# A change to a kernel

A Trainium2 kernel in Tile. Each change is traced through the code before it is run; then its result is given, and at the end why.

## The inputs

From the reference program:

~~~python
kernel_name = 'mk_seq_postln_d1_jaxref_r4_00c25b'
~~~

The reference program's inputs, by name, type and shape:

~~~text
L0_attn_hidden_states: float32 [8, 1024, 256]
L0_attn_Wq: float32 [256, 256]
L0_attn_bq: float32 [256]
L0_attn_Wk: float32 [256, 256]
L0_attn_bk: float32 [256]
L0_attn_Wv: float32 [256, 256]
L0_attn_bv: float32 [256]
L0_attn_Wo: float32 [256, 256]
L0_attn_bo: float32 [256]
L0_attn_gru_const: float32 [1, 16, 1, 1]
L0_attn_gru_W: float32 [8, 16]
L0_attn_gru_b: float32 [8]
L0_attn_rel_embed: float32 [80, 16]
L0_ffn_Wr: float32 [8, 256]
L0_ffn_W1: float32 [8, 256, 1024]
L0_ffn_b1: float32 [8, 1024]
L0_ffn_W2: float32 [8, 1024, 256]
L0_ffn_b2: float32 [8, 256]
L0_ffn_fw1: float32 [256, 1024]
L0_ffn_fb1: float32 [1024]
L0_ffn_fw2: float32 [1024, 256]
L0_ffn_fb2: float32 [256]
~~~

## The kernel

This version passes the check below. Parts that the changes do not touch are left out, as marked.

~~~python
import math
from contextlib import ExitStack
import numpy as np
import concourse.bass as bass
import concourse.tile as tile
from concourse import mybir
from concourse.masks import make_identity
from concourse._compat import with_exitstack
F32 = mybir.dt.float32
BF16 = mybir.dt.bfloat16
I32 = mybir.dt.int32
F32R = mybir.dt.float32r
AF = mybir.ActivationFunctionType
ALU = mybir.AluOpType
AX = mybir.AxisListType
PSUM = bass.MemoryType.PSUM
DRAM = bass.MemoryType.DRAM
P = 128
H, D = 16, 16
NG, HG = 4, 4
E = H * D
NE, TOP_K = 8, 2
# ... lines 23 to 36 stand in the diff
FAR_AWAY = 1 << 20
FULL, GRAN = 3, 256
def bucket_of(rel):
    rel = np.asarray(rel, np.int32)
    nb = NBUCKET // 2
    exact = nb // 2
    dist = np.abs(rel)
    large = np.log(np.maximum(dist, 1).astype(np.float32) / np.float32(exact))
    large = large / np.float32(math.log(MAX_DIST / exact)) * np.float32(nb - exact)
    large = np.minimum((np.float32(exact) + large).astype(np.int32), nb - 1)
    return (rel > 0) * nb + np.where(dist < exact, dist, large)
# ... lines 48 to 52 left out
def tile_attention_moe(
    ctx: ExitStack,
    tc: tile.TileContext,
    x: bass.AP,
    wq: bass.AP,
    wk: bass.AP,
    wv: bass.AP,
# ... lines 60 to 77 left out
):
    nc = tc.nc
    B, N, _ = x.shape
    T = B * N
    NI = N // P
    NCH = N // CH
    IPC = CH // P
    NK = E // P
    NF = FF // P
    CAP = capacity(T)
# ... lines 88 to 91 left out
    keep = ctx.enter_context(tc.tile_pool(name="keep", bufs=1))
    dram = ctx.enter_context(tc.tile_pool(name="dram", bufs=1, space=DRAM))
    xd = dram.tile([ROWS, E + META], F32, name="xd")
    yd = dram.tile([FB0 + 1, E], F32, name="yd")
    ident = keep.tile([P, P], F32, name="ident")
# ... lines 97 to 101 left out
    def layernorm(ypool, ys, outs, tag):
        n = len(ys)
        mv = ypool.tile([P, n, 2], F32, tag=f"mv{tag}", name="mv")
        for t, y in enumerate(ys):
# ... lines 106 to 109 left out
        nc.vector.tensor_scalar(rstd, mv[:, :, 1], EPS, None, ALU.add)
        rs = ypool.tile([P, n], F32, tag=f"rs{tag}", name="rs")
        nc.gpsimd.tensor_tensor(rs, rstd, neghalf[:, :n], ALU.pow)
        for t, (y, o) in enumerate(zip(ys, outs)):
            nc.vector.tensor_scalar(
                o, y, mv[:, t, 0:1], rs[:, t : t + 1], ALU.subtract, ALU.mult
            )
    with ExitStack() as at:
        cst = at.enter_context(tc.tile_pool(name="cst", bufs=1))
        perb = at.enter_context(tc.tile_pool(name="perb", bufs=2))
        once = at.enter_context(tc.tile_pool(name="once", bufs=1))
# ... lines 121 to 127 stand in the diff
        STEPS = NI * NCH
        UNITS = B * UB
# ... lines 130 to 141 stand in the diff
        nc.sync.dma_start(
            out=gb_ld.rearrange("p g o -> p (g o)"), in_=gru_b.to_broadcast([P, 8])
        )
        gw_ld = cst.tile([P, 2, 4], F32, name="gw_ld")
        nc.sync.dma_start(out=gw_ld.rearrange("p g o -> p (g o)"), in_=gru_w)
        gc_sb = cst.tile([P, H], F32, name="gc_sb")
        nc.sync.dma_start(out=gc_sb, in_=gru_c.to_broadcast([P, H]))
        wq_sb = cst.tile([P, NK, E], F32, name="wq_sb")
        wk_sb = cst.tile([P, NK, E], F32, name="wk_sb")
        bq_sb = cst.tile([P, NK], F32, name="bq_sb")
        bk_sb = cst.tile([P, NK], F32, name="bk_sb")
        for sb, src in ((wk_sb, wk), (wq_sb, wq)):
            for k in range(NK):
                nc.scalar.dma_start(
                    out=sb[:, k, :].rearrange("p (h d) -> p h d", d=D),
                    in_=src[k * P : (k + 1) * P, :].rearrange("p (h w) -> p h w", w=32)[
                        :, :, :D
                    ],
                )
        for h in range(H):
            k, r = divmod(h * D, P)
            nc.scalar.dma_start(
                out=bk_sb[r : r + D, k : k + 1],
# ... lines 165 to 173 left out
        bo_sb = cst.tile([P, E], F32, name="bo_sb")
# ... lines 175 to 185 left out
        scale = 1.0 / math.sqrt(D)
# ... lines 187 to 190 left out
        gb = cst.tile([P, 2], F32, name="gb")
# ... lines 192 to 202 left out
        anti = cst.tile([P, P], F32, name="anti")
# ... lines 204 to 208 left out
        ones = cst.tile([P, P], F32, name="ones")
        nc.gpsimd.memset(ones, 1.0)
        later = cst.tile([P, P], F32, name="later")
        nc.gpsimd.memset(later, -1.0)
        nc.gpsimd.affine_select(
            out=later, in_=later, compare_op=ALU.is_gt, fill=0.0, base=0,
            pattern=[[-1, P]], channel_multiplier=1,
        )
        sel = cst.tile([4, 4, 32], F32, name="sel")
        nc.gpsimd.memset(sel, 0.0)
        nc.gpsimd.affine_select(
            out=sel, in_=sel, compare_op=ALU.not_equal, fill=1.0, base=0,
            pattern=[[-1, 4], [0, 32]], channel_multiplier=1,
        )
        rank = cst.tile([P, NE], F32, name="rank")
        nc.gpsimd.iota(
            rank, pattern=[[-1, NE]], base=NE, channel_multiplier=0,
            allow_small_or_imprecise_dtypes=True,
        )
        number = cst.tile([P, NI], F32, name="number")
        nc.gpsimd.iota(
            number, pattern=[[P, NI]], base=0, channel_multiplier=1,
# ... lines 231 to 237 stand in the diff
        nc.vector.tensor_copy(embT, pe[:H, :NBUCKET])
        strip = work.tile([H, STRIP], F32, tag="bias", name="strip")
        buckets = bucket_of(np.arange(STRIP) - EDGE)
        cuts = [0, *(np.flatnonzero(np.diff(buckets)) + 1), STRIP]
        for lo, hi in zip(cuts[:-1], cuts[1:]):
            bk = int(buckets[lo])
            nc.vector.tensor_copy(
                strip[:, int(lo) : int(hi)],
                embT[:, bk : bk + 1].to_broadcast([H, int(hi - lo)]),
            )
        back = work.tile([H, STRIP], F32, tag="bias", name="back")
        for lo, hi in zip(cuts[:-1], cuts[1:]):
            bk = int(buckets[lo])
            nc.vector.tensor_copy(
                back[:, STRIP - int(hi) : STRIP - int(lo)],
                embT[:, bk : bk + 1].to_broadcast([H, int(hi - lo)]),
            )
        nc.sync.dma_start(out=stripd, in_=back)
        blocks = dram.tile([H, P, WIN], F32, name="blocks")
# ... lines 257 to 269 stand in the diff
        nc.gpsimd.memset(zero, 0.0)
# ... lines 271 to 276 stand in the diff
                "(p r c) -> p r c", p=P, c=E
            )
            r = flat.shape[1]
# ... lines 280 to 285 stand in the diff
        for t in QS:
            nc.gpsimd.tensor_copy(t[R_FAR:], pattern[R_FAR:R_ALL])
        for h in range(HP):
            for part in range(2):
                r = R_FAR + part * NI
                nc.sync.dma_start(out=pattern[r : r + NI, h, :], in_=kcr[:NI, :])
            nc.sync.dma_start(out=pattern[R_SHIFT:R_ALL, h, :], in_=kcr[8:9, :])
        for t in KS:
            nc.gpsimd.tensor_copy(t[R_FAR:], pattern[R_FAR:R_ALL])
        incl = [cst.tile([P, NE + 1, NI], F32, name=f"incl{i}") for i in range(2)]
# ... lines 296 to 298 left out
        at.enter_context(tc.manual_schedule())
        def clearing():
            for rows in (xd[:, :], yd[1:, :]):
                per, width = rows.shape[0] // P, rows.shape[1]
                spread = rows.rearrange("(p n) e -> p n e", p=P)
                for lo in range(0, per, 4):
                    n = min(4, per - lo)
                    nc.sync.dma_start(
                        out=spread[:, lo : lo + n, :],
                        in_=zero[:, :, :width].to_broadcast([P, n, width]),
                    )
                    yield
# ... lines 311 to 330 stand in the diff
                for tt in range(2):
                    for k in range(NK):
                        nc.tensor.matmul(
                            pg[:, tt, :],
                            xT[:, k, (t + tt) * P : (t + tt + 1) * P],
                            wg[:, k].rearrange("p h g -> p (h g)"),
                            start=(k == 0),
                            stop=(k == NK - 1),
                        )
                nc.vector.tensor_tensor(
                    z[:, t : t + 2].rearrange("p t h g -> p (t h) g"),
                    pg.rearrange("p t (h g) -> p (t h) g", g=2),
                    gb.unsqueeze(1).to_broadcast([P, 2 * H, 2]),
                    ALU.add,
# ... lines 345 to 355 stand in the diff
            g = rt.tile([P, NI, H], F32, tag="g", name="g")
            nc.vector.tensor_tensor(
                g,
                z[:, :, 1].rearrange("p (t h) -> p t h", t=NI),
                gc_sb.unsqueeze(1).to_broadcast([P, NI, H]),
                ALU.mult,
            )
            gf = g.rearrange("p t h -> p (t h)")
            nc.vector.scalar_tensor_tensor(gf, gf, 1.0, z[:, :, 0], ALU.subtract, ALU.mult)
            nc.vector.tensor_scalar(gf, gf, 2.0, None, ALU.add)
            yield
            pr = bank("pr")
            nc.tensor.matmul(pr[:, : NI * H], anti, gf, start=True, stop=True)
            me.grev = rt.tile([P, NI, H], F32, tag="grev", name="grev", bufs=2)
            nc.vector.tensor_copy(me.grev.rearrange("p t h -> p (t h)"), pr[:, : NI * H])
            yield
            for c in range(NCH):
                pt = bank("pgt")
                for i in range(IPC):
                    nc.tensor.transpose(
                        pt[:H, i * P : (i + 1) * P], g[:, c * IPC + i, :], ident
                    )
                gT = work.tile([H, CH], F32, tag="qk", name="gT")
                nc.scalar.copy(gT, pt[:H, :])
                nc.sync.dma_start(out=gd[b % 2][:, c * CH : (c + 1) * CH], in_=gT)
                fs = []
                for side, bk in enumerate(far_bk):
                    f = rt.tile([H, CH], F32, tag=("far", "x1T")[side], name="far")
                    nc.scalar.activation(
                        f, pt[:H, :], AF.Identity, scale=embT[:, bk : bk + 1]
                    )
# ... lines 387 to 404 stand in the diff
                                nc.sync.dma_start(
                                    out=fd[b % 2][i, j, :, lo:hi],
# ... lines 407 to 443 stand in the diff
            for j in range(0, NI, 2):
                pv = bank("pv")
                pvv = pv.rearrange("p (j e) -> p j e", j=2)
                for jj in range(2):
                    for k in range(NK):
                        nc.tensor.matmul(
                            pvv[:, jj, :],
                            xT[:, k, (j + jj) * P : (j + jj + 1) * P],
                            wv_sb[:, k, :],
                            start=(k == 0),
                            stop=(k == NK - 1),
                        )
                for jj in range(2):
                    nc.vector.tensor_tensor(
                        v[:, j + jj, :, 0:D],
                        pvv[:, jj, :].rearrange("p (h d) -> p h d", h=H),
                        bv_sb.rearrange("p (h d) -> p h d", h=H),
# ... lines 461 to 466 stand in the diff
                po = bank("po")
                pov = po.rearrange("p (t e) -> p t e", t=2)
                for tt in range(2):
                    for k in range(NK):
                        nc.tensor.matmul(
                            pov[:, tt, :],
# ... lines 473 to 475 left out
                            stop=(k == NK - 1),
                        )
                nc.vector.tensor_tensor(
                    xt[:, t : t + 2, :E], xt[:, t : t + 2, :E], pov, ALU.add
                )
                yield
            mv = rt.tile([P, NI, 2], F32, tag="mva", name="mva")
            for t in range(NI):
                st = rt.tile([P, 6], F32, tag="sta", name="sta")
                nc.vector.bn_stats(st, xt[:, t, :E])
                nc.vector.bn_aggr(mv[:, t, :], st)
                if t % 2:
                    yield
            rstd = rt.tile([P, NI], F32, tag="rstda", name="rstda")
# ... lines 490 to 502 left out
            for t in range(0, NI, 2):
# ... lines 504 to 510 left out
                x1T = rt.tile([P, 2, NK, P], F32, tag="x1T", name="x1T")
# ... lines 512 to 522 left out
            def small(tag, *shape):
                return rt.tile([P, *shape], F32, tag=tag, name=f"{tag}{b}")
# ... lines 525 to 539 left out
            for k in range(TOP_K):
# ... lines 541 to 545 left out
                first = small(f"first{k}", NI)
# ... lines 547 to 605 left out
            for k in range(TOP_K):
                nc.vector.tensor_tensor(oh[k], oh[k], place, ALU.mult)
                s = small(f"s{k}", NI)
                nc.vector.tensor_reduce(s, oh[k], AX.X, ALU.add)
                diff = small(f"diff{k}", NI)
                nc.vector.tensor_tensor(diff, fbrow, s, ALU.subtract)
                nc.vector.tensor_tensor(diff, diff, fell, ALU.mult)
                nc.vector.tensor_tensor(s, s, diff, ALU.add)
                nc.vector.tensor_copy(slot_i[k][:, ts], s)
                nc.vector.tensor_scalar(xt[:, :, M_PL + k], s, 1.0, None, ALU.add)
                nc.vector.tensor_tensor(top[k], top[k], both, ALU.mult)
                nc.vector.tensor_tensor(xt[:, :, M_W + k], top[k], stay, ALU.mult)
                yield
            nc.vector.tensor_tensor(xt[:, :, M_W], xt[:, :, M_W], fell, ALU.add)
            nc.vector.tensor_scalar(
                xt[:, :, M_TOK], number, float(b * N), None, ALU.add
            )
            yield
            for t in range(NI):
                col = b * NI + t
                for k in range(TOP_K):
                    nc.gpsimd.indirect_dma_start(
                        out=xd[:, :],
                        out_offset=bass.IndirectOffsetOnAxis(
                            ap=slot_i[k][:, col : col + 1], axis=0
                        ),
# ... lines 632 to 642 stand in the diff
                nc.sync.dma_start(
# ... lines 644 to 649 stand in the diff
                    in_=fd[b % 2][:, :, hp * HP : (hp + 1) * HP, :].rearrange(
# ... lines 651 to 713 stand in the diff
                for a in range(0, 6, 2):
                    dgb[a] = diagonal(0, a // 2)
# ... lines 716 to 755 stand in the diff
            )
        def stack_shift(u):
            nc.scalar.copy(QS[u % 3][R_SHIFT:R_ALL], STG[R_SHIFT:R_ALL])
# ... lines 759 to 777 stand in the diff
                    me.gb[j][:, :, off : off + hi - lo],
                    ALU.add,
                )
            pr = work.tile([P, HP, CH], F32, tag="pr", name=f"pr{u}_{j}", bufs=3)
            nc.scalar.activation(pr, sc, AF.Exp)
            me.pr = (me.pr if c else []) + [pr]
        def products(u, j, prs):
            b, hp = divmod(u, UB)
            for c in range(NCH):
                for h in range(HP):
                    r = (c * HP + h) * 32
                    nc.tensor.matmul(
                        o_acc[r : r + D + 1, :],
                        batches[b].v[:, j, hp * HP + h, :],
# ... lines 792 to 795 left out
        def finish(u, stage):
            b, hp = divmod(u, UB)
            me = units[u]
            if stage == 0:
                me.osb = work.tile([P, CH], F32, tag="osb", name=f"osb{u}", bufs=1)
                nc.scalar.copy(me.osb, o_acc)
                me.sums = rt.tile([P, 4 * CH // P], F32, tag="sums", name=f"sums{u}")
# ... lines 803 to 809 left out
            elif stage == 1:
                nc.vector.reciprocal(me.sums, me.sums)
                me.recs = rt.tile([4, CH], F32, tag="recs", name=f"recs{u}")
                for r in range(4):
                    nc.sync.dma_start(
                        out=me.recs[r : r + 1, :].rearrange("o (p n) -> o p n", p=32),
                        in_=me.sums[r * 32 : (r + 1) * 32, :],
                    )
            else:
                pb = bank("pb")
                nc.tensor.matmul(
                    pb, sel.rearrange("p h m -> p (h m)"), me.recs, start=True, stop=True
                )
                nc.vector.tensor_tensor(me.osb, me.osb, pb, ALU.mult)
                if hp == 0:
                    batches[b].oD = once.tile([P, NK, N], F32, tag="oD", name=f"oD{b}")
                oD = batches[b].oD
                k, r0 = divmod(hp * HP * D, P)
                for c in range(NCH):
                    for h in range(HP):
                        r = (c * HP + h) * 32
                        nc.sync.dma_start(
                            out=oD[r0 + h * D : r0 + (h + 1) * D, k, c * CH : (c + 1) * CH],
                            in_=me.osb[r : r + D, :],
                        )
# ... lines 835 to 841 stand in the diff
        clear = clearing()
        for u in range(2):
            for which in range(2):
# ... lines 845 to 852 stand in the diff
                stack_shift(0)
        run_out(first)
# ... lines 855 to 900 stand in the diff
            if u and s == 2:
                finish(u - 1, 1)
# ... lines 903 to 909 stand in the diff
        tok = ex.enter_context(tc.tile_pool(name="tok", bufs=4))
        hid = ex.enter_context(tc.tile_pool(name="hid", bufs=2))
        sm = ex.enter_context(tc.tile_pool(name="sm", bufs=3))
        ps_t = ex.enter_context(tc.tile_pool(name="ps_t", bufs=2, space=PSUM))
        ps_h = ex.enter_context(tc.tile_pool(name="ps_h", bufs=4, space=PSUM))
        ps_y = ex.enter_context(tc.tile_pool(name="ps_y", bufs=2, space=PSUM))
        b1_sb = wpool.tile([P, NE + 1, NF], F32, name="b1_sb", bufs=1)
        nc.sync.dma_start(out=b1_sb, in_=b1)
        place1 = wpool.tile([P, IPC], F32, name="place1", bufs=1)
        nc.gpsimd.iota(
            place1, pattern=[[P, IPC]], base=1, channel_multiplier=1,
            allow_small_or_imprecise_dtypes=True,
        )
        of = out.rearrange("b n e -> (b n) e")
        def load_rows(row, size, tag="xs", bufs=3):
            xs = tok.tile(
                [P, size // P, E + META], F32, tag=tag, name=f"xs{row}", bufs=bufs
            )
            nc.sync.dma_start(
                out=xs,
                in_=xd[row : row + size, :].rearrange("(t p) e -> p t e", p=P),
            )
            return xs
        def chunk(e, row, size, xs, w1_sb, w2_sb, b2_sb):
            n = size // P
            xsT = hid.tile([P, NK, CH], F32, tag="xsT", name=f"xsT{row}")
            for k in range(NK):
                pt = ps_t.tile([P, CH], F32, tag="pt", name=f"pt{row}_{k}")
# ... lines 938 to 945 left out
            for k in range(TOP_K):
                end = small(f"end{k}")
# ... lines 948 to 957 left out
            end = ends[0]
            if e < NE:
                end = small("end")
                nc.vector.tensor_tensor(end, ends[0], ends[1], ALU.add)
            dst = small("dst")
# ... lines 963 to 993 left out
            for f in range(NF):
# ... lines 995 to 1003 left out
                nc.scalar.activation(
                    hT[:, f, :size], ph[:, :size], AF.Gelu, bias=b1_sb[:, e, f : f + 1],
                    scale=1.0,
# ... lines 1007 to 1009 left out
                py = ps_y.tile([P, E], F32, tag="py", name=f"py{row}_{t}")
# ... lines 1011 to 1057 left out
        rest = CAP - FULL * CH
        ws = expert_weights(0)
        xs = load_rows(0, CH)
        for e in range(NE):
            count = nc.values_load(counts[0:1, e : e + 1])
            for c in range(FULL):
                if c < FULL - 1:
                    then = load_rows(e * CAP + (c + 1) * CH, CH)
                else:
                    then = load_rows(e * CAP + FULL * CH, rest, "xr", 1)
                    first = load_rows((e + 1) * CAP, CH)
# ... lines 1069 to 1082 left out
def laid_out(inputs):
# ... lines 1084 to 1103 left out
    laid = {
# ... lines 1105 to 1113 left out
        "gru_w": np.tile(i["gru_W"].T, (P // D, 1)),
# ... lines 1115 to 1127 left out
def kernel(**inputs):
# ... lines 1129 to 1133 left out
    args = [
        nc.dram_tensor(name, a.shape, mybir.dt.from_np(a.dtype), kind="ExternalInput").ap()
# ... lines 1136 to 1138 left out
    args.append(nc.dram_tensor("out_0_dram", shape, F32, kind="ExternalOutput").ap())
# ... lines 1140 to 1143 left out
~~~

## The check

Each version is built for the chip and then run in the instruction-level simulator with its race detector on. The run must end, and the outputs must be finite and agree with the reference within bounds. A version can fail by a data race, a semaphore race, a deadlock, NaN or inf, wrong values, a read of memory that it has not written, or a refusal by the build. The simulator fills memory that was never written with NaN and refuses most reads of bytes that still belong to an earlier tile. Tile gives a tile its slot at its first write; tiles of one tag take their slots in the order in which the code first writes them, while other ready work may be reordered; a deadlock over slots is found when the kernel is built. The race detector takes semaphore waits and drains, with what follows from them, as order. Queue order serves between TensorE's matmuls and transposes, except in the row-tile case below; on another engine it does not order a compute instruction's write after an earlier compute instruction's read, whatever the distance. It also counts as data races, when nothing orders them, two engines on one PSUM bank and 32-partition quadrant, reads included; two matmuls from different row tiles of one tiling mode into one bank and quadrant; and two Pool instructions in which different Q7 cores both read or both write the same 16 partitions, the cores being counted from each operand's start partition. A wait on an engine's compute instruction covers its earlier compute instructions. Most reads of SBUF or PSUM bytes last written under another tensor's name are refused, padding included.

## Change 1, to the kernel above

~~~diff
--- before.py
+++ after.py
@@ -23,14 +23,18 @@
 FF = 1024
 NBUCKET, MAX_DIST = 80, 200
 CH = 512
+REACH = 192
 NEAR = 2
 EDGE = (NEAR + 1) * P - 1
 STRIP = 2 * EDGE + 2
-WIN = (2 * NEAR + 1) * P
+WIN = P + 2 * REACH
+HALF = P // 2
+MWIN = (2 * NEAR + 1) * P - HALF
 FAR_ROW, SHIFT_ROW = D, D + 8
 R_FAR, R_SHIFT, R_ALL = 4 * D, 96, 97
 HP = 2
-LEAD = 20
+LEAD = 21
+SHIFT_AT = -(LEAD - 1) % 16
 EPS = 1e-5
 META = 5
 M_TOK, M_PL, M_W = E, E + 1, E + 3
@@ -121,7 +125,7 @@
         work = at.enter_context(tc.tile_pool(name="work", bufs=2))
         rt = at.enter_context(tc.tile_pool(name="rt", bufs=1))
         ps_s = at.enter_context(tc.tile_pool(name="ps_s", bufs=2, space=PSUM))
-        ps_m = at.enter_context(tc.tile_pool(name="ps_m", bufs=2, space=PSUM))
+        ps_m = at.enter_context(tc.tile_pool(name="ps_m", bufs=1, space=PSUM))
         ps_x = at.enter_context(tc.tile_pool(name="ps_x", bufs=1, space=PSUM))
         ps_o = at.enter_context(tc.tile_pool(name="ps_o", bufs=1, space=PSUM))
         UB = H // HP
@@ -130,12 +134,21 @@
         def bank(name):
             return ps_x.tile([P, CH], F32, tag="bank", name=name)
         def load_x(b):
-            xt = perb.tile([P, NI, E + META], F32, tag="xt", name=f"xt{b}")
+            xt = once.tile([P, NI, E + META], F32, tag="xt", name=f"xt{b}")
             nc.sync.dma_start(
                 out=xt[:, :, :E], in_=x[b].rearrange("(t p) e -> p t e", p=P)
             )
-            return xt
-        xt_first = load_x(0)
+            batches[b].xt = xt
+        def load_piece(b, n):
+            xp = work.tile([P, 2, E], F32, tag="xp", name=f"xp{b}_{n}")
+            nc.sync.dma_start(
+                out=xp,
+                in_=x[b, n * 2 * P : (n + 1) * 2 * P, :].rearrange(
+                    "(t p) e -> p t e", p=P
+                ),
+            )
+            return xp
+        first_pieces = [load_piece(0, n) for n in range(2)]
         emb = work.tile([NBUCKET, H], F32, tag="osb", name="emb", bufs=1)
         nc.sync.dma_start(out=emb, in_=rel)
         gb_ld = cst.tile([P, 2, 4], F32, name="gb_ld")
@@ -231,7 +244,7 @@
             allow_small_or_imprecise_dtypes=True,
         )
         stripd = dram.tile([H, STRIP], F32, name="stripd")
-        stripb = dram.tile([H, STRIP], BF16, name="stripb")
+        stripb = dram.tile([2, H, STRIP], BF16, name="stripb")
         pe = bank("pe")
         nc.tensor.transpose(pe[:H, :NBUCKET], emb, ident[:NBUCKET, :NBUCKET])
         embT = cst.tile([H, NBUCKET], F32, name="embT")
@@ -257,13 +270,20 @@
         sd = stripd[:, :]
         nc.sync.dma_start(
             out=blocks,
-            in_=bass.AP(sd.tensor, sd.offset + P, [[STRIP, H], [-1, P], [1, WIN]]),
+            in_=bass.AP(
+                sd.tensor, sd.offset + EDGE + 1 - REACH, [[STRIP, H], [-1, P], [1, WIN]]
+            ),
         )
-        strip16 = work.tile([H, STRIP], BF16, tag="biasb", name="strip16")
-        nc.vector.tensor_copy(strip16, strip)
-        nc.sync.dma_start(out=stripb, in_=strip16)
-        far = bucket_of(np.arange(NEAR * P + 1, N))
-        farn = bucket_of(-np.arange(NEAR * P + 1, N))
+        strip16 = work.tile([H, 2, STRIP], BF16, tag="biasb", name="strip16")
+        nc.vector.memset(strip16, 0.0)
+        nc.vector.tensor_copy(strip16[:, 0, : STRIP - HALF], strip[:, HALF:])
+        nc.vector.tensor_tensor(
+            strip16[:, 1, : STRIP - HALF], strip[:, : STRIP - HALF], strip[:, HALF:],
+            ALU.subtract,
+        )
+        nc.sync.dma_start(out=stripb.rearrange("a h u -> h a u"), in_=strip16)
+        far = bucket_of(np.arange(REACH + 1, N))
+        farn = bucket_of(-np.arange(REACH + 1, N))
         assert len(set(far)) == 1 and len(set(farn)) == 1
         far_bk = (int(farn[0]), int(far[0]))
         zero = cst.tile([P, 1, E + META], F32, name="zero")
@@ -271,6 +291,7 @@
         gd = [dram.tile([H, N], F32, name=f"gd{i}") for i in range(2)]
         qd = [dram.tile([2, E, N], F32, name=f"qd{i}") for i in range(2)]
         kd = [dram.tile([2, E, N], F32, name=f"kd{i}") for i in range(2)]
+        dd = [dram.tile([2, E, N // 2], F32, name=f"dd{i}") for i in range(2)]
         fd = [dram.tile([2, NI, H, N], F32, name=f"fd{i}") for i in range(2)]
         for t in fd:
             flat = t.rearrange("a j h n -> (a j h n)").rearrange(
@@ -280,6 +301,7 @@
             nc.sync.dma_start(out=flat, in_=zero[:, :, :E].to_broadcast([P, r, E]))
         QS = [cst.tile([R_ALL, HP, N], F32R, name=f"qs{i}") for i in range(3)]
         KS = [cst.tile([R_ALL, HP, N], F32R, name=f"ks{i}") for i in range(3)]
+        KD = [cst.tile([4 * D, HP, N // 2], F32R, name=f"ks_d{i}") for i in range(2)]
         STG = cst.tile([P, HP, N], F32, name="stage")
         pattern = STG
         nc.gpsimd.memset(pattern[R_FAR:], 0.0)
@@ -311,20 +333,24 @@
             nc.sync.dma_start(out=yd[0:1, :], in_=zero[0:1, 0, :E])
         class Batch:
             pass
-        def prologue(b, xt, me):
-            me.xt = xt
+        def prologue(b, pieces):
+            me = batches[b]
             xT = once.tile([P, NK, N], F32, tag="xT", name=f"xT{b}")
-            for k in range(NK):
-                for c in range(NCH):
-                    pt = bank("pt")
-                    for i in range(IPC):
+            for n in range(NI // 2):
+                pt = bank("pt")
+                ptv = pt.rearrange("p (k t n) -> p k t n", k=NK, t=2)
+                for k in range(NK):
+                    for t in range(2):
                         nc.tensor.transpose(
-                            pt[:, i * P : (i + 1) * P],
-                            xt[:, c * IPC + i, k * P : (k + 1) * P],
-                            ident,
+                            ptv[:, k, t, :], pieces[n][:, t, k * P : (k + 1) * P], ident
                         )
-                    nc.scalar.copy(xT[:, k, c * CH : (c + 1) * CH], pt)
-                    yield
+                nc.scalar.copy(
+                    xT[:, :, n * 2 * P : (n + 1) * 2 * P],
+                    pt.rearrange("p (k n) -> p k n", k=NK),
+                )
+                if n + 2 < NI // 2:
+                    pieces.append(load_piece(b, n + 2))
+                yield
             z = work.tile([P, NI, H, 2], F32, tag="z", name="z", bufs=1)
             for t in range(0, NI, 2):
                 pg = bank("pg")[:, : 4 * H].rearrange("p (t m) -> p t m", t=2)
@@ -345,11 +371,6 @@
                 )
                 yield
             z = z.rearrange("p t h g -> p (t h) g")
-            nc.gpsimd.tensor_tensor(
-                xt[:, :, :E], xt[:, :, :E], bo_sb.unsqueeze(1).to_broadcast([P, NI, E]),
-                ALU.add,
-            )
-            yield
             nc.scalar.activation(z, z, AF.Tanh, scale=0.5)
             yield
             nc.vector.tensor_scalar(z, z, 0.5, 0.5, ALU.mult, ALU.add)
@@ -387,18 +408,14 @@
                     fs.append(f)
                 yield
                 for side, f in enumerate(fs):
-                    parts = [
-                        work.tile([H, CH], F32, tag=f"part{i}", name="part")
-                        for i in range(2)
-                    ]
-                    nc.gpsimd.tensor_copy(parts[0].bitcast(F32R), f)
-                    nc.gpsimd.tensor_tensor(
-                        parts[1].bitcast(F32R), f, parts[0], ALU.subtract
-                    )
+                    part = work.tile([H, CH], F32, tag="part", name="part")
+                    nc.gpsimd.tensor_copy(part.bitcast(F32R), f)
+                    nc.gpsimd.tensor_tensor(f.bitcast(F32R), f, part, ALU.subtract)
+                    parts = part, f
                     for i in range(2):
                         for j in range(NI):
-                            lo, hi = ((j + NEAR + 1) * P, N) if side == 0 else (
-                                0, (j - NEAR) * P
+                            lo, hi = ((j + 1) * P + REACH, N) if side == 0 else (
+                                0, j * P - REACH
                             )
                             lo, hi = max(lo, c * CH), min(hi, (c + 1) * CH)
                             if lo < hi:
@@ -407,37 +424,49 @@
                                     in_=parts[i][:, lo - c * CH : hi - c * CH],
                                 )
                     yield
-            for m in range(NK):
+            def halves(m):
                 for w_sb, b_sb, dst in ((wk_sb, bk_sb, kd), (wq_sb, bq_sb, qd)):
                     for c in range(NCH):
                         cs = slice(c * CH, (c + 1) * CH)
+                        ms = slice(m * P, (m + 1) * P)
                         pq = bank("pq")
                         for k in range(NK):
                             nc.tensor.matmul(
-                                pq,
-                                w_sb[:, k, m * P : (m + 1) * P],
-                                xT[:, k, cs],
-                                start=(k == 0),
-                                stop=(k == NK - 1),
+                                pq, w_sb[:, k, ms], xT[:, k, cs],
+                                start=(k == 0), stop=(k == NK - 1),
                             )
                         t = work.tile([P, CH], F32, tag="qk", name="qk")
                         nc.scalar.activation(
                             t, pq, AF.Identity, bias=b_sb[:, m : m + 1], scale=1.0
                         )
-                        parts = [
-                            work.tile([P, CH], F32, tag=f"part{i}", name="part")
-                            for i in range(2)
-                        ]
-                        nc.gpsimd.tensor_copy(parts[0].bitcast(F32R), t)
-                        nc.gpsimd.tensor_tensor(
-                            parts[1].bitcast(F32R), t, parts[0], ALU.subtract
-                        )
-                        for i in range(2):
+                        if dst is kd:
+                            dif = rt.tile([P, 2, CH // 2], F32, tag="dif", name="dif")
+                            tv = t.rearrange("p (j a n) -> p j a n", a=2, n=HALF)
+                            nc.vector.tensor_tensor(
+                                dif[:, 1, :].rearrange("p (j n) -> p j n", n=HALF),
+                                tv[:, :, 0, :], tv[:, :, 1, :], ALU.subtract,
+                            )
+                            nc.vector.tensor_copy(
+                                dif[:, 0, :].bitcast(F32R), dif[:, 1, :]
+                            )
+                            nc.vector.tensor_tensor(
+                                dif[:, 1, :].bitcast(F32R), dif[:, 1, :], dif[:, 0, :],
+                                ALU.subtract,
+                            )
                             nc.sync.dma_start(
-                                out=dst[b % 2][i, m * P : (m + 1) * P, cs], in_=parts[i]
+                                out=dd[b % 2][
+                                    :, ms, c * (CH // 2) : (c + 1) * (CH // 2)
+                                ].rearrange("a r n -> r a n"),
+                                in_=dif,
                             )
-                        me.rows = m * P if c < NCH - 1 or dst is kd else (m + 1) * P
+                        part = work.tile([P, CH], F32, tag="part", name="part")
+                        nc.gpsimd.tensor_copy(part.bitcast(F32R), t)
+                        nc.gpsimd.tensor_tensor(t.bitcast(F32R), t, part, ALU.subtract)
+                        for i, half in enumerate((part, t)):
+                            nc.sync.dma_start(out=dst[b % 2][i, ms, cs], in_=half)
                         yield
+                me.rows = (m + 1) * P
+            yield from halves(0)
             v = perb.tile([P, NI, H, D + 1], F32, tag="v", name=f"v{b}")
             me.v = v
             nc.gpsimd.memset(v[:, :, :, D : D + 1], 1.0)
@@ -461,6 +490,13 @@
                         ALU.add,
                     )
                 yield
+            yield from halves(1)
+        def add_bias(b, t):
+            xt = batches[b].xt
+            nc.gpsimd.tensor_tensor(
+                xt[:, t : t + 2, :E], xt[:, t : t + 2, :E],
+                bo_sb.unsqueeze(1).to_broadcast([P, 2, E]), ALU.add,
+            )
         def epilogue(b, me):
             xt, oD = me.xt, me.oD
             for t in range(0, NI, 2):
@@ -632,11 +668,12 @@
                         in_=xt[:, t, :],
                         in_offset=None,
                     )
-                yield
+                    yield
         batches = [Batch() for _ in range(B)]
         units = [Batch() for _ in range(UNITS)]
         def load_unit(u, which):
             b, hp = divmod(u, UB)
+            assert batches[b].rows >= (hp + 1) * HP * D
             src, order = ((kd[b % 2], (0, 1, 0, 1)), (qd[b % 2], (0, 0, 1, 1)))[which]
             for r, part in enumerate(order):
                 rows = src[part, hp * HP * D : (hp + 1) * HP * D, :]
@@ -644,6 +681,12 @@
                     out=STG[r * D : (r + 1) * D, :, :],
                     in_=rows.rearrange("(h d) n -> d h n", d=D),
                 )
+                if not which:
+                    rows = dd[b % 2][part, hp * HP * D : (hp + 1) * HP * D, :]
+                    nc.sync.dma_start(
+                        out=STG[R_FAR + r * D : R_FAR + (r + 1) * D, :, : N // 2],
+                        in_=rows.rearrange("(h d) n -> d h n", d=D),
+                    )
             if which:
                 nc.sync.dma_start(
                     out=STG[R_FAR : R_FAR + 2 * NI, :, :],
@@ -651,63 +694,102 @@
                         "a j h n -> (a j) h n"
                     ),
                 )
-                biasb = work.tile([P, HP, WIN], BF16, tag="biasb", name=f"biasb{u}")
-                sd = stripb[:, :]
-                nc.sync.dma_start(
-                    out=biasb,
-                    in_=bass.AP(
-                        sd.tensor, sd.offset + hp * HP * STRIP,
-                        [[1, P], [STRIP, HP], [1, WIN]],
-                    ),
-                )
+                biasb = work.tile([P, HP * 2 * MWIN + HALF], BF16, tag="biasb", name=f"biasb{u}")
+                view = biasb[:, : HP * 2 * MWIN].rearrange(
+                    "p (h a u) -> p h a u", h=HP, a=2
+                )
+                sd = stripb[:, :, :]
+                for a in range(2):
+                    nc.sync.dma_start(
+                        out=view[:, :, a, :],
+                        in_=bass.AP(
+                            sd.tensor, sd.offset + (a * H + hp * HP) * STRIP,
+                            [[1, P], [STRIP, HP], [1, MWIN]],
+                        ),
+                    )
+                nc.gpsimd.memset(view[:HALF, :, :, :HALF], 0.0)
+                nc.gpsimd.memset(view[HALF:, :, :, MWIN - HALF :], 0.0)
                 units[u].biasb = biasb
         def stack(u, which):
             dst, n = ((KS, R_FAR), (QS, R_FAR + 2 * NI))[which]
             nc.gpsimd.tensor_copy(dst[u % 3][:n], STG[:n])
+            if not which:
+                nc.gpsimd.tensor_copy(KD[u % 2], STG[R_FAR:, :, : N // 2])
         def load_bias(u):
-            b, hp = divmod(u, UB)
+            hp = u % UB
             bias = work.tile([P, HP, WIN], F32, tag="bias", name=f"bias{u}")
             nc.sync.dma_start(
                 out=bias,
                 in_=blocks[hp * HP : (hp + 1) * HP, :, :].rearrange("h p u -> p h u"),
             )
-            gates = work.tile([P, HP, N], F32, tag="gates", name=f"gates{u}")
+            units[u].bias, units[u].gates, units[u].gb = bias, {}, {}
+        SPLIT = 3
+        def load_gates(u, which):
+            b, hp = divmod(u, UB)
+            lo, hi = (near(0)[0], near(SPLIT - 1)[1]) if which == 0 else (
+                near(SPLIT)[0], near(NI - 1)[1]
+            )
+            gates = rt.tile([P, HP, hi - lo], F32, tag=f"gates{which}", name=f"gates{u}")
             gr = gd[b % 2][:, :]
             nc.sync.dma_start(
                 out=gates,
-                in_=bass.AP(gr.tensor, gr.offset + hp * HP * N, [[0, P], [N, HP], [1, N]]),
-            )
-            units[u].bias, units[u].gates, units[u].gb = bias, gates, {}
+                in_=bass.AP(
+                    gr.tensor, gr.offset + hp * HP * N + lo, [[0, P], [N, HP], [1, hi - lo]]
+                ),
+            )
+            units[u].gates[which] = lo, gates
         def near(j):
-            return max(j - NEAR, 0) * P, min(j + NEAR + 1, NI) * P
+            return max(j * P - REACH, 0), min((j + 1) * P + REACH, N)
         def gate_biases(u, j):
             me = units[u]
             lo, hi = near(j)
-            off = lo - (j - NEAR) * P
+            off = lo - (j * P - REACH)
+            at, gates = me.gates[int(j >= SPLIT)]
             gb_ = work.tile([P, HP, WIN], F32, tag="gb", name=f"gb{u}_{j}", bufs=3)
             nc.gpsimd.tensor_tensor(
                 gb_[:, :, off : off + hi - lo],
                 me.bias[:, :, off : off + hi - lo],
-                me.gates[:, :, lo:hi],
+                gates[:, :, lo - at : hi - at],
                 ALU.mult,
             )
             me.gb[j] = gb_
         def diagonal(u, i):
             b, hp = divmod(u, UB)
             dg = work.tile([P, HP, P], BF16, tag="dgb", name=f"dgb{u}_{i}", bufs=5)
-            nc.gpsimd.tensor_tensor(
-                dg,
-                anti.unsqueeze(1).to_broadcast([P, HP, P]),
-                batches[b].grev[:, i, hp * HP : (hp + 1) * HP]
-                .unsqueeze(2)
-                .to_broadcast([P, HP, P]),
-                ALU.mult,
-            )
+            for h in range(HP):
+                n = hp * HP + h
+                nc.vector.tensor_scalar(
+                    dg[:, h, :], anti, batches[b].grev[:, i, n : n + 1], None, ALU.mult
+                )
             return dg
         dgb = {}
-        def maxima(m):
+        def half_scores(m, a):
             u, n = divmod(m, STEPS)
             i, h = divmod(n, HP)
+            me = units[u]
+            lo, hi = max(i - NEAR, 0), min(i + NEAR + 1, NI)
+            pm = ps_m.tile([P, NI, HALF], F32, tag=f"pm{a}", name=f"pm{a}")
+            if a:
+                rows, keys = R_FAR, KD[u % 2][:, h, :].rearrange("p (j n) -> p j n", n=HALF)
+            else:
+                rows = R_SHIFT
+                keys = KS[u % 3][:R_SHIFT, h, :].rearrange("p (j n) -> p j n", n=P)[:, :, HALF:]
+            nc.tensor.matmul(
+                pm, QS[u % 3][:rows, h, i * P : (i + 1) * P], keys, start=True, stop=False
+            )
+            at = (h * 2 + a) * MWIN + (lo - i + NEAR) * P
+            nc.tensor.matmul(
+                pm[:, lo:hi, :],
+                dgb[m - h][:, h, :],
+                me.biasb[:, at : at + (hi - lo) * P].rearrange("p (j n) -> p j n", n=P)[
+                    :, :, :HALF
+                ],
+                start=False,
+                stop=True,
+            )
+            return pm
+        def max_first(m):
+            u, n = divmod(m, STEPS)
             me = units[u]
             ahead = m + 6
             if m == 0:
@@ -716,40 +798,35 @@
             if ahead % 2 == 0 and ahead < UNITS * STEPS:
                 dgb[ahead] = diagonal(ahead // STEPS, ahead % STEPS // HP)
             if n == 0:
-                me.mh = rt.tile([P, HP, NI, NCH], F32, tag="mh", name=f"mh{u}", bufs=2)
-            qs, ks = QS[u % 3], KS[u % 3]
-            for kc in range(NCH):
-                lo = max(i - NEAR, kc * IPC)
-                hi = min(i + NEAR + 1, (kc + 1) * IPC)
-                pm = ps_m.tile([P, CH], F32, tag="pm", name="pm")
-                nc.tensor.matmul(
-                    pm,
-                    qs[:R_SHIFT, h, i * P : (i + 1) * P],
-                    ks[:R_SHIFT, h, kc * CH : (kc + 1) * CH],
-                    start=True,
-                    stop=(hi <= lo),
-                )
-                if hi > lo:
-                    nc.tensor.matmul(
-                        pm[:, (lo - kc * IPC) * P : (hi - kc * IPC) * P],
-                        dgb[m - h][:, h, :],
-                        me.biasb[:, h, (lo - i + NEAR) * P : (hi - i + NEAR) * P],
-                        start=False,
-                        stop=True,
-                    )
-                nc.vector.tensor_reduce(me.mh[:, h, i, kc : kc + 1], pm, AX.X, ALU.max)
-            if n == STEPS - 1:
-                me.mr = rt.tile([P, HP * NI], F32, tag="mr", name=f"mr{u}", bufs=2)
-                nc.vector.tensor_reduce(
-                    me.mr, me.mh.rearrange("p h i c -> p (h i) c"), AX.X, ALU.max,
-                    negate=True,
-                )
+                me.mh = rt.tile([P, HP, NI], F32, tag="mh", name=f"mh{u}", bufs=2)
+            me.over = rt.tile([P, CH], F32, tag="over", name="over")
+            nc.scalar.activation(
+                me.over, half_scores(m, 1).rearrange("p j n -> p (j n)"), AF.Relu
+            )
+        def max_second(m):
+            units[m // STEPS].rest = half_scores(m, 0)
+        def max_fold(m):
+            u, n = divmod(m, STEPS)
+            i, h = divmod(n, HP)
+            me = units[u]
+            nc.vector.tensor_tensor_reduce(
+                out=me.over,
+                in0=me.rest.rearrange("p j n -> p (j n)"),
+                in1=me.over,
+                scale=1.0,
+                scalar=-3.0e38,
+                op0=ALU.add,
+                op1=ALU.max,
+                accum_out=me.mh[:, h, i : i + 1],
+            )
         def shift(u):
             me = units[u]
             pmr = bank("pmr")
-            nc.tensor.transpose(pmr[: HP * NI, :P], me.mr, ident)
+            nc.tensor.transpose(
+                pmr[: HP * NI, :P], me.mh.rearrange("p h i -> p (h i)"), ident
+            )
             row = rt.tile([HP * NI, P], F32, tag="row", name=f"row{u}", bufs=2)
-            nc.scalar.copy(row, pmr[: HP * NI, :P])
+            nc.scalar.mul(row, pmr[: HP * NI, :P], -1.0)
             nc.sync.dma_start(
                 out=STG[R_SHIFT:R_ALL].rearrange("o h (i q) -> o (h i) q", q=P),
                 in_=row,
@@ -759,19 +836,22 @@
         def scores(u, j, c):
             me = units[u]
             qs, ks = QS[u % 3], KS[u % 3]
-            sc = ps_s.tile([P, HP, CH], F32, tag="sc", name=f"sc{u}_{j}")
+            me.sc = ps_s.tile([P, HP, CH], F32, tag="sc", name=f"sc{u}_{j}")
             for h in range(HP):
                 nc.tensor.matmul(
-                    sc[:, h, :],
+                    me.sc[:, h, :],
                     ks[:, h, j * P : (j + 1) * P],
                     qs[:, h, c * CH : (c + 1) * CH],
                     start=True,
                     stop=True,
                 )
+        def exps(u, j, c):
+            me = units[u]
+            sc = me.sc
             lo, hi = near(j)
             lo, hi = max(lo, c * CH), min(hi, (c + 1) * CH)
             if lo < hi:
-                off = lo - (j - NEAR) * P
+                off = lo - (j * P - REACH)
                 nc.vector.tensor_tensor(
                     sc[:, :, lo - c * CH : hi - c * CH],
                     sc[:, :, lo - c * CH : hi - c * CH],
@@ -835,7 +915,7 @@
         def run_out(gen):
             for _ in gen:
                 pass
-        first = prologue(0, xt_first, batches[0])
+        first = prologue(0, first_pieces)
         batches[0].rows = 0
         while batches[0].rows < P:
             next(first)
@@ -845,8 +925,13 @@
                 load_unit(u, which)
                 stack(u, which)
         load_bias(0)
+        for which in range(2):
+            load_gates(0, which)
         for m in range(LEAD):
-            maxima(m)
+            max_first(m)
+            max_second(m)
+            if m < LEAD - 1:
+                max_fold(m)
             next(first, None)
             if m == STEPS:
                 shift(0)
@@ -855,46 +940,68 @@
         for j in range(2):
             gate_biases(0, j)
         G = UNITS * STEPS
-        fill = iter(())
-        def chain(b):
+        fills = []
+        def end(b):
             if b:
                 yield from epilogue(b - 1, batches[b - 1])
+                yield
+                yield
+            load_x(b)
+            for _ in range(4):
+                yield
+            for t in range(0, NI, 2):
+                add_bias(b, t)
+                yield
+        def begin(b):
             if b + 1 < B:
-                xt = load_x(b + 1)
-                for _ in range(6):
-                    yield
-                yield from prologue(b + 1, xt, batches[b + 1])
+                batches[b + 1].rows = 0
+                pieces = [load_piece(b + 1, n) for n in range(2)]
+                yield
+                yield
+                yield from prologue(b + 1, pieces)
         for g in range(G + 7):
             u, s = divmod(g, STEPS)
             j, c = divmod(s, NCH)
             b, sb = divmod(g, UB * STEPS)
+            m = g + LEAD
             if g < G:
                 if sb == 8:
-                    fill = chain(b)
-                for which, at_ in enumerate((3, 7)):
+                    for f in fills:
+                        assert next(f, None) is None
+                    fills = [end(b), begin(b)]
+                for which, at_ in enumerate((1, 5)):
                     if u + 2 < UNITS:
                         if s == at_:
                             load_unit(u + 2, which)
                         if s == at_ + 3:
                             stack(u + 2, which)
-                if s == 8 and u + 1 < UNITS:
-                    load_bias(u + 1)
+                if u + 1 < UNITS:
+                    if s == 8:
+                        load_bias(u + 1)
+                    for which, at_ in enumerate((9, 12)):
+                        if s == at_:
+                            load_gates(u + 1, which)
                 scores(u, j, c)
+                if m < G:
+                    max_first(m)
+                if m <= G:
+                    max_fold(m - 1)
+                exps(u, j, c)
             if c == 0 and 0 < g <= G:
                 pu, pj = (u, j - 1) if j else (u - 1, NI - 1)
                 products(pu, pj, prs)
             if c == 1 and g < G:
                 prs = units[u].pr
             if g < G:
+                if m < G:
+                    max_second(m)
                 if c == 0:
                     gu, gj = divmod(g // 2 + 2, NI)
                     if gu < UNITS:
                         gate_biases(gu, gj)
-                if g + LEAD < G:
-                    maxima(g + LEAD)
-                if s == STEPS - LEAD % STEPS and u + 1 < UNITS:
+                if s == SHIFT_AT and u + 1 < UNITS:
                     shift(u + 1)
-                if s == STEPS - LEAD % STEPS + 2 and u + 1 < UNITS:
+                if s == SHIFT_AT + 2 and u + 1 < UNITS:
                     stack_shift(u + 1)
             if u and s == 0:
                 finish(u - 1, 0)
@@ -903,7 +1010,9 @@
             if u and s == 5:
                 finish(u - 1, 2)
             next(clear, None)
-            next(fill, None)
+            for f in fills[g % 2 :] + fills[: g % 2]:
+                if next(f, run_out) is not run_out:
+                    break
         run_out(epilogue(B - 1, batches[B - 1]))
     with ExitStack() as ex:
         wpool = ex.enter_context(tc.tile_pool(name="wpool", bufs=2))
~~~

### Trace

1. Hunks, in order.
 - Constants: REACH=192, WIN=512, HALF=64, MWIN=576, LEAD=21, SHIFT_AT=-(20)%16=12.
 - Pools: `ps_m` has bufs=1 with tags pm0 and pm1. `xt` moves to `once`. Tag `xp` is new.
 - `stripb` becomes [2,H,STRIP]. `blocks` is re-windowed. `strip16` holds a shifted half and a difference.
 - New DRAM `dd` and new SBUF `KD` [64,2,512] F32R.
 - Prologue: pieces, `part` with in-place residuals, `dif`, and `halves(0)`/`halves(1)`.
 - `load_unit` also fills STG rows 64..127. `biasb` becomes one flat row with two memsets.
 - Gates are split into two `rt` tags. `diagonal` moves to VectorE.
 - `maxima` becomes `max_first`, `max_second` and `max_fold`, with tag `over` in `rt` (bufs=1).
 - `scores` is split from `exps`. `end` and `begin` are interleaved through `fills`.

2. PSUM: `sc` is [P,2,512] F32, two banks by two bufs = 4. pm0 and pm1 take 2, `bank` 1, `ps_o` 1. The total is 8, which fits exactly.

3. SBUF growth per partition: KD +8192, xp +4096, biasb +4352, over and dif +4096. Savings: xt 8352, gates 16384-11264=5120, bias and gb 5120, part 4096. The net is about -1950 bytes, so space is no concern.

4. Bias window. The old index is p+u-383. The a=0 slice reads `strip[:, HALF:]`, the key 64 further on. The a=1 slice holds strip[u]-strip[u+64]. The largest index is 127+575=702, below 704. For h=1, a=1, `at`=1728 and 1728+640=2368, exactly the width 2*2*576+64. The unwritten last 64 columns are dropped by `[:, :, :HALF]`.

5. Zeroed corners. For key block j=i-2, far begins at query (j+1)*128+192 = i*128+64, which is reversed partition p<64. `memset(view[:HALF, :, :, :HALF], 0.0)` clears that. For j=i+2, far holds below i*128+64, or p>=64, and the other memset matches. In the a=1 difference the far bias cancels. This closes.

6. Does row 96 of STG, now overwritten by `dd` loads, destroy the shift row? `shift(u+1)` is at s=12 and `stack_shift(u+1)` at s=14; the loads are at s=1 and s=5. They do not overlap. The KD copy reads rows 64..127, columns 0..511, all written by the four `dd` DMAs. The Q7 cores reading rows 64..79 differ between the KD copy (core 0) and the QS copy of `STG[:80]` (core 4), but DMAs into those rows stand between the two, so semaphores order them.

7. Lead distances. m=g+21 reaches unit u+2 at s=11, after `stack(u+2,1)` at s=8. KD[u%2] is rewritten at s=4, when unit u has no maxima left. The last fold of unit u+1 comes at s=11, before `shift` at 12. Gates 0 is last used at s=0 and reloaded at 9; gates 1 is last used at s=10 and reloaded at 12. All close.

8. `rows` for unit 8: `load_unit(8,0)` is at g=97. `begin(0)` needs 2 steps plus 21 to finish `halves(0)` and gets far more. The assertion holds.

9. Operands of `max_fold`: in0 is PSUM and in1 is SBUF, so at most one tensor comes from PSUM. That is legal by the Trainium skill's PSUM page.

10. Which `over` does a fold read? In the main loop the order is
 `max_first(m)` then `max_fold(m - 1)`,
and `max_first` does `me.over = rt.tile([P, CH], F32, tag="over", name="over")`. At g=0, m=21: `units[1].over` is rebound to step 21's tile, and then `max_fold(20)` adds it to `rest` of step 20. The maximum is thus mixed from two steps. It is only the softmax shift, which is negated into the shift row and cancels in the normalisation while scores stay moderate. By itself this may well stay within bounds.

11. The same order at a unit boundary, g=11, m=32: `units[2].over` is a new tile, and the ACT Relu writes it. Next comes `max_fold(31)`, with `me = units[1]`, whose `over` is the tile made at m=31. It is both `in1` and `out`. The tag has one slot (`rt` has bufs=1, and no bufs is passed). So the new tile's first write is traced while the old tile still has a later accessor.
 The release of the old tile depends on all its accessors, `max_fold(31)` among them. The code stands under `tc.manual_schedule()`, so the order is the written one. The Relu needs the slot, and the slot is freed only by an instruction placed after the Relu. In written order that cannot be satisfied.

12. Could the fold be taken first, since it is on VectorE? It needs only `rest` of 31 and the old tile, so engine queues alone would not form a cycle. Whether manual scheduling lets it pass the blocked Relu is not printed. This leaves some doubt.

13. A second slot hazard: `f` for side 1 uses tag "x1T" in `rt`, one slot, and is live across two yields. Previously epilogue and prologue ran in sequence; now `fills` alternates them. For b>=1, `begin` steps fall on odd sb. The c=0 `fs` are made at sb=35 and side 1 is read at 39; for c=1 these are 41 and 45.
 `epilogue(b-1)` starts at 8 on even sb. `po` takes 8..14 and the statistics 16..22; the `x1T` loop follows after lines left out. Should an `x1T` be made at 36 or 42, its writer waits for a Pool read traced later. That read sits behind `gate_biases(38)`, which needs the VectorE add of step 37. The add is behind `max_fold(36)`, which needs the ACT Relu of 37. If ACT writes `x1T`, this is a true cycle. The exact step depends on unseen yields, so it is possible, not shown.

14. Other slots: `xp` piece n+2 is loaded after the transposes of n. `oD` of batch b is first written at sb=21, after the last `po` read at 14. pm0 is refilled only after the fold of the step before. These are sound.

15. Ranking: the `over` slot at m=32 comes first, for every input, while the program is being scheduled. The `x1T` sharing is second. The mixed maxima of step 10 would only matter afterwards and probably cancel. The forecast is a slot deadlock found at build, with some chance that the scheduler lets the VectorE fold go ahead.

Verdict before the run: it deadlocks (chance of passing: 22 in 100).

### Result

The version deadlocked.

~~~text
DeadlockException: Deadlock detected!
Tile pm0_5242 (needed by I-5243, InstMatmult from kernel.py::777) is waiting for a slot of tag 'pm0' (without tag= or offset=, a tile's tag is its name) of pool 'ps_m' (bufs=1); all of that tag's slots are held by pm0_5205.
Tile x1T_5215 (needed by I-5216, InstTensorCopy from kernel.py::548) is waiting for a slot of tag 'x1T' (without tag= or offset=, a tile's tag is its name) of pool 'rt' (bufs=1); all of that tag's slots are held by far_5185.
Tile gb10_5_5278 (needed by I-5279, InstTensorTensor from kernel.py::749) is waiting for a slot of tag 'gb' of pool 'work' (bufs=3); all of that tag's slots are held by gb10_2_5079, gb10_3_5144, gb10_4_5208.
If the tiles on a line above must be live at the same time, raise bufs= for their tag or give some of them another tag.
  line 1249, in kernel: with _tile.TileContext(nc) as tc:
~~~

## Trying a fix

Step 13 found it: at sb=36 the copy I-5216 needs the `x1T` slot held by far_5185, whose Pool reads queue behind I-5279, writer of gb10_5. That waits for gb10_2's last add. The patch separates the tags and also mends step 10's order of `max_first` and `max_fold`.

~~~diff
--- before.py
+++ after.py
@@ -402,5 +402,5 @@
                 fs = []
                 for side, bk in enumerate(far_bk):
-                    f = rt.tile([H, CH], F32, tag=("far", "x1T")[side], name="far")
+                    f = rt.tile([H, CH], F32, tag=f"far{side}", name="far")
                     nc.scalar.activation(
                         f, pt[:H, :], AF.Identity, scale=embT[:, bk : bk + 1]
@@ -983,8 +983,8 @@
                             load_gates(u + 1, which)
                 scores(u, j, c)
+                if m <= G:
+                    max_fold(m - 1)
                 if m < G:
                     max_first(m)
-                if m <= G:
-                    max_fold(m - 1)
                 exps(u, j, c)
             if c == 0 and 0 < g <= G:
~~~

The epilogue no longer waits for the prologue's `far` tile. The new tag costs 2048 bytes per partition; step 3's saving of about 1950, plus 256 from `mh` and `mr`, covers it. With the swap each fold reads its own `over`, and the next Relu waits only for an earlier fold. A tag shared in left-out lines, or a race that the deadlock hid, remains the main risk. Chance of passing: 77 in 100.

The patched version passed the check.

The separate tags remove the wait of `x1T` on a `far` tile that the message reports, and the pass shows that the new tag fits; the patched version was not run on a chip. The separate tags add no order in the printed lines and cost 2048 bytes per partition. The swap does add some: within a unit the Relu of a step now waits, through the one `over` slot, for the fold of the step before, where the old order had it wait for the fold before that. The swap gives each fold its own step's `over`, but no run tested either hunk alone, and whether the old order would have failed stays unknown.

## Why change 1 failed

The rule, from the message, is that a new tile waits while its tag's slots are all held. Under `tc.manual_schedule()` that wait closes a cycle when the holder's last read stands behind work that needs the waiting engine's later work. Here that work is I-5279, which needs the VectorE add of step 37. The line of I-5216 is left out, so its engine is not printed: if it is VectorE, the add is queued behind the copy itself; if it is ACT, the add is queued behind the fold, which reads the Relu queued after the copy. The kernel before the change shared the tag too, but its single `chain` finished `epilogue` before `prologue` began.

The order of `max_first` and `max_fold` is a fault too: a rebound attribute gives the later reader the new tile.

On a chip. The build stops while the instructions are being ordered, so no program exists and nothing reaches a chip.

The trace in hindsight. The main cause given was wrong. Step 11 decided for the `over` slot: "In written order that cannot be satisfied" is false. The Relu waits on ACT, while the fold of 31 on VectorE needs only its older tile and `rest`. The message names no `over`, and its held `gb` tiles are of unit 10, far past g=11. Step 15, "the `over` slot at m=32 comes first", is false: the stop is at g=164 to 166.

Step 13 had the real pair, but rested on left-out yields and an unprinted engine. The result settles the step as 36; the engine stays unprinted. Step 12's doubt is settled too: the fold goes ahead.

Step 10's mixed maxima are real in the code; their effect on values was not run.

To carry over. When generators that ran in sequence are interleaved, list every tag both use and check whether one can hold all of its slots across a yield; then follow the blocked engine's later work to the release. Each engine's queue must be followed separately before a late reader is called a deadlock.
